# A change to a kernel

A Trainium2 kernel in raw Bass. Each change is traced through the code before it is run; then its result is given, and at the end why.

## The inputs

The reference program's inputs, by name, type and shape:

~~~text
x: float32 [4, 1024, 256]
ctx_1024: float32 [4, 154, 256]
mask_1x1xSxS2_bk0: bool [1, 1, 1024, 154]
L0_xattn_Wq: float32 [256, 256]
L0_xattn_Wk: float32 [256, 256]
L0_xattn_Wv: float32 [256, 256]
L0_xattn_Wo: float32 [256, 256]
L0_xattn_bo: float32 [256]
L0_ffn_weight: float32 [256, 256]
L0_ffn_bias: float32 [256]
~~~

## The kernel

This version passes the check below. Parts that the changes do not touch are left out, as marked.

~~~python
from contextlib import ExitStack
import concourse.bass as bass
from concourse import mybir
ALU = mybir.AluOpType
ACT = mybir.ActivationFunctionType
X = mybir.AxisListType.X
XY = mybir.AxisListType.XY
F32 = mybir.dt.float32
F16 = mybir.dt.float16
BF16 = mybir.dt.bfloat16
F8 = mybir.dt.float8e4
I32 = mybir.dt.int32
U8 = mybir.dt.uint8
RMAX = bass.bass_isa.ReduceOp.max
P = 128
H = 16
DK = 16
NP = H // 2
G = H // 4
T = 4
R = P * T
LW = 32
KR = 97 + H
KM = 97
NEG = -60000.0
EPS = 1e-5
RS = 64.0
SB = 2
MB = 3
ZX = 10
ZX_0 = 7
ZC = 14
LAG = 3
NU = T * NP
EARLY = 26
WITH = (2, 2, 3, 2, 1, 2, 1, 3, 1, 2, 3, 2, 5, 2, 1, 0, 0, 0, 0, 0)
WITH_0 = (0, 1, 2, 2, 2, 2, 1, 3, 1, 5, 3, 2, 2, 3, 2, 1, 0, 0, 0, 0)
MZ = 15
CH = 5
NC = G * CH
def units(with_z, z, part=0, parts=1):
    lo, n = sum(with_z[:z]), with_z[z]
    return range(lo + n * part // parts, lo + n * (part + 1) // parts)
def at(k, per, plus=0):
    return k[0] * (2 * per) + (k[1] * per + plus)
def ahead(k, d):
    n = k[1] + d
    return (k[0] + n // 2, n % 2)
def first(k, d=0):
    return isinstance(k[0], int) and 2 * k[0] + k[1] - d < 0
def xattn_ffn(nc, x, ctx, mask, wq, wk, wv, wo, bo, wf, bf, out):
    B, S, D = x.shape
    SK = ctx.shape[1]
    C = D // P
    L = SK - P
    KP = P + LW
    CT = SK // 2
    NB = B * S // R
    VB = H * LW + G * P
    ST = S // R
    assert D == C * P and D == H * DK and 0 < L <= LW and ST == 2 and CT * 2 == SK and NB == 2 * B
    x_rows = x.rearrange("b (s p t) c -> (b s) p t c", p=P, t=T)
    out_rows = out.rearrange("b (s p t) c -> (b s) p t c", p=P, t=T)
    mask_rows = mask.rearrange("a h (s p t) k -> p s t (a h k)", p=P, t=T)
    q_dram = nc.dram_tensor("q_dram", (2, 2, D, R), F16, kind="Internal").ap()
    k_dram = nc.dram_tensor("k_dram", (2, D, B * KP), F16, kind="Internal").ap()
    s_dram = nc.dram_tensor("s_dram", (H * R,), F32, kind="Internal").ap()
    r_dram = nc.dram_tensor("r_dram", (2, H * R), F16, kind="Internal").ap()
    with ExitStack() as stack:
        def sb(name, shape, dt):
            return stack.enter_context(nc.sbuf_tensor(name, shape, dt))
        def sem(name):
            return stack.enter_context(nc.semaphore(name))
# ... lines 74 to 88 left out
        v_now = sb("v_now", [P, VB], F32)
        mask_in = sb("mask_in", [P, ST * T, SK], U8)
        row_keep = sb("row_keep", [P, ST * T], F32)
        col_part = sb("col_part", [P, SK], F32)
# ... lines 93 to 112 left out
        o_t = sb("o_t", [P, 2, G, R], F32)
# ... lines 114 to 122 left out
        x1 = sb("x1", [P, T, D], F32)
# ... lines 124 to 126 left out
        rs_c = sb("rs_c", [P, 2, T], F32)
        xq = sb("xq", [P, T, D], F8)
        xq_t = sb("xq_t", [P, C, R], BF16)
        x1_bf = sb("x1_bf", [P, T, D], F32)
        ff = sb("ff", [P, T, D], F16)
        y = sb("y", [P, 2, T, D], F32)
        raw = p_t[:].rearrange("p a c r -> p (a c r)")
        NW = C * D
        w_raw = raw[:, 0:4 * NW].rearrange("p (i o n) -> p i o n", i=4, o=C)
# ... lines 136 to 140 left out
        ctx_in = y[0:CT].rearrange("p a t c -> p (a t) c")
# ... lines 142 to 144 left out
        ctx_t = spare[:, 0:C * B * SK].rearrange("p (c k) -> p c k", c=C)
        keep = spare[:, C * B * SK:C * B * SK + ST * T * SK].rearrange("p (t k) -> p t k", k=SK)
        ps = stack.enter_context(nc.psum_tensor("ps", [P, 8, 512], F32))
        SC, OB, MX, GP = 0, SB, SB + 1, SB + 1 + MB
# ... lines 149 to 152 left out
        ctx_in_s = sem("ctx_in_s")
        w_in = [sem(f"w_in{i}") for i in range(5)]
# ... lines 155 to 208 left out
        pv_done = sem("pv_done")
        ot_out = sem("ot_out")
        a_in = [sem("a_in0"), sem("a_in1")]
        sums_sent = sem("sums_sent")
# ... lines 213 to 224 left out
        lnc_pool = sem("lnc_pool")
        xq_ready = sem("xq_ready")
        xqt_done = sem("xqt_done")
        xqt_out = sem("xqt_out")
        x1bf_ready = sem("x1bf_ready")
        ff_done = sem("ff_done")
        ff_out = sem("ff_out")
        y_ready = sem("y_ready")
# ... lines 233 to 236 left out
            sem(f"past_{e}") for e in ("sp", "pool", "act", "dve", "pe"))
        LAST = (B - 1, 1)
        block = stack.enter_context(nc.Block())
        @block.sync
        def _(sp):
            def load_x_a(k):
                if not first(k, 2):
                    sp.wait_ge(xn_ready, at(k, 1, -1))
                sp.sem_inc(past_sp, 1)
                sp.dma_start(x_a[:, k[1]], x_rows[bass.ds(at(k, 1), 1)].rearrange("s p t c -> p (s t) c")
                             ).then_inc(x_a_in[k[1]], 16)
            def send_q(k):
                sp.wait_ge(qhi_out, at(k, C, C))
                sp.wait_ge(qlo_out, at(k, C, C))
                for n, part in enumerate((q_hi, q_lo)):
                    sp.dma_start(q_dram[k[1], n].rearrange("(c p) r -> p c r", p=P), part[:]).then_inc(q_sent, 16)
            def stack_q(k, half):
                sp.wait_ge(q_sent, at(k, 32, 32))
                if not first(k, 2):
                    sp.sem_inc(past_sp, 1)
                    sp.wait_ge(sc_done, at(k, NC, (half - 3) * NC // 2))
                for n, part in enumerate((0, 0, 1)):
                    sp.dma_start(q_st[32 * n:32 * n + 32, k[1], 4 * half:4 * half + 4],
                                 q_dram[k[1], part].rearrange("(p d) r -> d p r", d=32)[:, 4 * half:4 * half + 4]
                                 ).then_inc(q_stacked[k[1]][half], 16)
            def stack_m(k):
                sp.wait_ge(mt_out, at(k, 1, 1))
                sp.dma_start(q_st[KM:KR, k[1]], m_t[:, None, :].to_broadcast([H, NP, R])).then_inc(m_stacked[k[1]], 16)
            def outputs(k, g):
                sp.wait_ge(ot_out, at(k, G, g + 1))
                if g == 0 and not first(k, 2):
                    sp.sem_inc(past_sp, 1)
                    sp.wait_ge(at_ready, at(k, C, -C))
                sp.dma_start(a_raw[64 * (g % 2):64 * (g % 2) + 64, k[1], g // 2], o_t[0:P:2, k[1], g]
                             ).then_inc(a_in[k[1]], 16)
            def gather_sums(k):
                sp.wait_ge(ot_out, at(k, G, G))
                sp.dma_start(s_dram.rearrange("(g i r) -> i g r", i=4, r=R), o_t[1:P:32, k[1]]
                             ).then_inc(sums_sent, 16)
                sp.wait_ge(sums_sent, at(k, 16, 16))
                if not first(k, 1):
                    sp.sem_inc(past_sp, 1)
                    sp.wait_ge(recip, at(k, 1))
                sp.dma_start(sums[:, :], s_dram.rearrange("(p w) -> p w", p=P)).then_inc(sums_in, 16)
            def send_reciprocals(k):
                sp.wait_ge(rs_split, at(k, 2, 2))
                sp.dma_start(r_dram.rearrange("i (p w) -> p i w", p=P), rs_16[:]).then_inc(rs_sent, 16)
                sp.wait_ge(rs_sent, at(k, 16, 16))
                if not first(k, 1):
                    sp.sem_inc(past_sp, 1)
                    sp.wait_ge(rs_spread, at(k, C))
                sp.dma_start(rs_row[:, :], r_dram.rearrange("i (h r) -> (i h) r", r=R)).then_inc(rsrow_in, 16)
            def keys_of(b):
                return k_all[:].rearrange("r p s b k -> r (p s) (b k)")[:, :, bass.ds(b * KP, KP)]
            def half_of(keys, half):
                return keys[:, NP * half:NP * half + NP]
            def k_max_for(b, half):
                sp.dma_start(half_of(k_max[:].rearrange("r p s k -> r (p s) k"), half), half_of(keys_of(b), half)
                             ).then_inc(kmax_in[half], 16)
            def k_now_for(b, half):
                sp.dma_start(half_of(k_now[:].rearrange("r p s k -> r (p s) k"), half), half_of(keys_of(b), half)
                             ).then_inc(know_in[half], 16)
            def v_now_for(b, half):
                W = VB // 4
                sp.dma_start(v_now[:].rearrange("p (m n) -> p m n", m=2)[:, :, W * half:W * half + W],
                             v_all[:].rearrange("p b (m n) -> p (b m) n", m=2)[:, bass.ds(b * 2, 2),
                                                                              W * half:W * half + W]
                             ).then_inc(vnow_in[half], 16)
            sp.dma_start(mask_in[:, :, :].rearrange("p (s t) k -> p s t k", s=ST), mask_rows
                         ).then_inc(mask_in_s, 16)
            load_x_a((0, 0))
            sp.dma_start(w_raw[:, 0], wq.rearrange("(o p) n -> p o n", p=P)).then_inc(w_in[0], 16)
            load_x_a((0, 1))
            sp.wait_ge(one_made, 1)
            sp.dma_start(q_st[KM - 1:KM].rearrange("c i p r -> c (i p) r"),
                         one_row[0:1, None, :].to_broadcast([1, 2 * NP, R])).then_inc(q_ones, 16)
            sp.dma_start(q_st[KM:KR, 0, 0:NP // 2], one_row[:, None, :].to_broadcast([H, NP // 2, R])
                         ).then_inc(q_ones, 16)
            sp.dma_start(bo_all[:, :], bass.AP(bo.tensor, 0, [[0, P], [1, D]])).then_inc(bias_in, 16)
            sp.dma_start(bf_all[:, :], bass.AP(bf.tensor, 0, [[0, P], [1, D]])).then_inc(bias_in, 16)
            sp.wait_ge(k_ones_made, 1)
            sp.wait_ge(k_zeroed, 2)
            sp.dma_start(k_max[KM:KR].rearrange("r p s k -> r (p s) k"), k_ones).then_inc(ones_sent, 16)
            for b in range(B):
                sp.dma_start(k_all[KM:KR, :, :, b].rearrange("r p s k -> r (p s) k"), k_ones).then_inc(ones_sent, 16)
            sp.wait_ge(khi_out, 2 * C)
            sp.wait_ge(klo_out, 2 * C)
            for n, part in enumerate((k_hi, k_lo)):
                sp.dma_start(k_dram[n].rearrange("(c p) k -> p c k", p=P),
                             part[:].rearrange("p c b k -> p c (b k)")).then_inc(k_sent, 16)
            sp.wait_ge(k_sent, 32)
            for s in range(2):
                for n, part in enumerate((0, 1, 0)):
                    row = 32 * n + DK * s
                    sp.dma_start(k_max[row:row + DK, :, s],
                                 k_dram[part].rearrange("(p s d) k -> s d p k", s=2, d=DK)[s][:, :, 0:KP]
                                 ).then_inc(kmax_built, 16)
            sp.wait_ge(neg_made, 1)
            sp.dma_start(k_max[KM - 1:KM].rearrange("r p s k -> r (p s) k"),
                         bass.AP(neg_row[:].tensor, 0, [[KP, 1], [0, NP * 2], [1, KP]])).then_inc(kmax_built, 16)
            stack_q((0, 0), 0)
            stack_q((0, 0), 1)
            for s in range(2):
                for n, part in enumerate((0, 1, 0)):
                    row = 32 * n + DK * s
                    sp.dma_start(k_all[row:row + DK, :, s].rearrange("r p b k -> r p (b k)"),
                                 k_dram[part].rearrange("(p s d) k -> s d p k", s=2, d=DK)[s]).then_inc(k_built, 16)
            sp.dma_start(k_all[KM - 1:KM].rearrange("r p s b k -> r (p s b) k"),
                         bass.AP(neg_row[:].tensor, 0, [[KP, 1], [0, B * NP * 2], [1, KP]])).then_inc(k_built, 16)
            sp.wait_ge(k_built, 16 * 7)
            sp.wait_ge(ones_sent, 16 * (1 + B))
            for k in ((1, 0), (1, 1)):
                load_x_a(k)
            k_now_for(0, 0)
            sp.wait_ge(v_built, 2 + 4)
            sp.wait_ge(v_ones, 5)
            v_now_for(0, 0)
            send_q((0, 1))
            sp.wait_ge(q_ones, 32)
            sp.wait_ge(mhalf_out, 1)
            sp.dma_start(q_st[KM:KM + H // 2, 0, 0:NP // 2], m_t[0:H // 2, None, :].to_broadcast([H // 2, NP // 2, R])
                         ).then_inc(mhalf_stacked, 16)
            stack_q((0, 1), 0)
            k_now_for(0, 1)
            v_now_for(0, 1)
            stack_q((0, 1), 1)
            sp.wait_ge(mt_out, 1)
            sp.dma_start(q_st[KM:KR, 0, NP // 2:NP], m_t[:, None, :].to_broadcast([H, NP // 2, R])
                         ).then_inc(m_stacked[0], 16)
            def step(k, more=2, back=True):
                j, n, a = ahead(k, -1), ahead(k, 1), ahead(k, 2)
                if more > 1 and not first(k, 2):
                    load_x_a(a)
                if more > 0 and not first(k, 1):
                    stack_q(n, 1)
                if back and k[1] == 0:
                    sp.wait_ge(sc_done, at(k, NC))
                    sp.sem_inc(past_sp, 1)
                    k_now_for(k[0], 1)
                if back:
                    outputs(j, 3)
                    gather_sums(j)
                if back and k[1] == 0:
                    sp.wait_ge(pv_done, at(k, G))
                    sp.sem_inc(past_sp, 1)
                    v_now_for(k[0], 1)
                outputs(k, 0)
                if back:
                    send_reciprocals(j)
                if more > 1 and k[1] == 0:
                    sp.wait_ge(max_done, at(n, NU, NU // 2))
                    sp.sem_inc(past_sp, 1)
                    k_max_for(a[0], 0)
                if more > 0 and k[1] == 1:
                    sp.wait_ge(sc_done, at(k, NC, NC // 2))
                    sp.sem_inc(past_sp, 1)
                    k_now_for(n[0], 0)
                if more > 1:
                    send_q(a)
                outputs(k, 1)
                if more > 0 and k[1] == 1:
                    sp.wait_ge(pv_done, at(k, G, G // 2))
                    sp.sem_inc(past_sp, 1)
                    v_now_for(n[0], 0)
                if more > 0:
                    stack_m(n)
                if more > 1:
                    stack_q(a, 0)
                if more > 1 and k[1] == 0:
                    sp.wait_ge(max_done, at(n, NU, NU))
                    sp.sem_inc(past_sp, 1)
                    k_max_for(a[0], 1)
                outputs(k, 2)
            step((0, 0), back=False)
            step((0, 1))
            with sp.Fori(1, B - 1) as h:
                step((h, 0))
                step((h, 1))
            step((B - 1, 0), more=1)
            step(LAST, more=0)
            outputs(LAST, 3)
            gather_sums(LAST)
            send_reciprocals(LAST)
            for u in range(C):
                sp.wait_ge(y_last, u + 1)
                sp.dma_start(out_rows[NB - 1, :, 2 * u:2 * u + 2], y[:, 1, 2 * u:2 * u + 2]).then_inc(last_stored, 16)
            sp.wait_ge(last_stored, 16 * C)
        @block.gpsimd
        def _(pool):
# ... lines 426 to 434 left out
            def ln_a(k):
# ... lines 436 to 441 left out
                pool.wait_ge(lna_pool, at(k, 3, 2))
                nc.gpsimd.tensor_tensor(rs_a[:, 2], rs_a[:, 1], ve_a[:, 1], ALU.mult).then_inc(lna_pool, 1)
                pool.wait_ge(lna_pool, at(k, 3, 3))
                if not first(k, 1):
# ... lines 446 to 451 left out
            def load_x_c(k):
                if not first(k, 2):
                    pool.wait_ge(xbo_ready, at(k, 1, -1))
                    pool.sem_inc(past_pool, 1)
                pool.dma_start(x_c[:, k[1]], x_rows[bass.ds(at(k, 1), 1)].rearrange("s p t c -> p (s t) c")
                               ).then_inc(x_c_in[k[1]], 16)
            def residual(k):
                pool.wait_ge(bias_in, 32)
                pool.wait_ge(x_c_in[k[1]], at((k[0], 0), 8, 16))
                if not first(k, 1):
                    pool.wait_ge(x1_ready, at(k, C))
                nc.gpsimd.tensor_tensor(x_bo[:], x_c[:, k[1]], bo_all[:, None, :].to_broadcast([P, T, D]),
                                        ALU.add).then_inc(xbo_ready, 1)
            def ln_c(k):
                pool.wait_ge(lnc_stats, at(k, 1, 1))
                if not first(k, 1):
                    pool.wait_ge(xq_ready, at(k, T))
                nc.gpsimd.tensor_tensor(rs_c[:, 0], ve_c[:, 0], half[:, :], ALU.pow).then_inc(lnc_pool, 1)
                pool.wait_ge(lnc_pool, at(k, 2, 1))
                nc.gpsimd.tensor_tensor(rs_c[:, 1], rs_c[:, 0], ve_c[:, 1], ALU.mult).then_inc(lnc_pool, 1)
            def add_bias(k):
                pool.wait_ge(x1_ready, at(k, C, C))
                if not first(k, 1):
                    pool.wait_ge(y_ready, at(k, 1, 1))
                nc.gpsimd.tensor_tensor(x1_bf[:], x1[:], bf_all[:, None, :].to_broadcast([P, T, D]), ALU.add
                                        ).then_inc(x1bf_ready, 1)
            def finish(k):
                pool.wait_ge(x1bf_ready, at(k, 1, 1))
                pool.wait_ge(ff_out, at(k, C, C))
                nc.gpsimd.tensor_tensor(y[:, k[1]], x1_bf[:], ff[:], ALU.add).then_inc(y_ready, 1)
                pool.wait_ge(y_ready, at(k, 1, 2))
                pool.sem_inc(past_pool, 1)
                pool.dma_start(out_rows[bass.ds(at(k, 1), 1)].rearrange("s p t c -> p (s t) c"), y[:, k[1]]
                               ).then_inc(stored[k[1]], 16)
# ... lines 486 to 506 left out
            def step(k, more=2, back=2):
                if more > 1:
                    ln_a(ahead(k, 2))
                load_x_c(k)
                if back > 1:
                    finish(ahead(k, -2))
                if back > 0:
                    residual(ahead(k, -1))
                    ln_c(ahead(k, -1))
                    add_bias(ahead(k, -1))
                if back > 1:
                    i = ahead(k, -2)
                    pool.wait_ge(stored[i[1]], at((i[0], 0), 8, 16))
            step((0, 0), back=0)
            step((0, 1), back=1)
            with pool.Fori(1, B - 1) as h:
                step((h, 0))
                step((h, 1))
            step((B - 1, 0), more=1)
            step(LAST, more=0)
            residual(LAST)
            ln_c(LAST)
            finish(ahead(LAST, -1))
            add_bias(LAST)
            pool.wait_ge(stored[0], 16 * B)
            pool.wait_ge(stored[1], 16 * (B - 1))
        @block.scalar
        def _(act):
            act.dma_start(w_raw[:, 1], wk.rearrange("(o p) n -> p o n", p=P)).then_inc(w_in[1], 16)
            act.dma_start(ctx_in, ctx.rearrange("b (u r) c -> r (b u) c", u=2)).then_inc(ctx_in_s, 16)
            for i, w in ((2, wv), (3, wo)):
                act.dma_start(w_raw[:, i], w.rearrange("(o p) n -> p o n", p=P)).then_inc(w_in[i], 16)
            act.dma_start(wf_raw, wf.rearrange("(o p) n -> p o n", p=P)).then_inc(w_in[4], 16)
            def evacuate(n, dst, src):
                act.wait_ge(pro_pe, n)
                nc.scalar.activation(dst, src, ACT.Copy).then_inc(pro_act, 1)
            def weight_out(n, i, bank):
                evacuate(n, w_t[:, i].rearrange("p c n -> p (c n)"), ps[:, bank])
            act.wait_ge(pool_const, 3)
            nc.scalar.activation(k_ones, ident[0:H, 0:H, None].to_broadcast([H, H, KP]), ACT.Copy
                                 ).then_inc(k_ones_made, 1)
            weight_out(1, 1, 0)
            for n in range(4):
                c, s = n // 2, n % 2
                evacuate(2 + n, ctx_t[:, c, s * 2 * SK:(s + 1) * 2 * SK], ps[:, 1 + n, 0:2 * SK])
            weight_out(6, 0, 5)
            for n in range(2 * C):
                c, s = n // 2, n % 2
                act.wait_ge(kt_done, n + 1)
                nc.scalar.activation(k_hi[:, c, 2 * s:2 * s + 2, 0:SK],
                                     ps[:, n, 0:2 * SK].rearrange("p (b k) -> p b k", b=2), ACT.Copy
                                     ).then_inc(khi_out, 1)
            def x_transposed(k):
                for c in range(C):
                    act.wait_ge(xt_done, at(k, C, c + 1))
                    if not first(k, 1) and c == 0:
                        act.wait_ge(q_done, at(k, C))
                    nc.scalar.activation(xn_t[:, c], ps[:, GP + c], ACT.Copy).then_inc(xt_out, 1)
            def q_high(k, c):
                act.wait_ge(q_done, at(k, C, c + 1))
                if not first(k, 1) and c == 0:
                    act.wait_ge(q_sent, at(k, 32))
                nc.scalar.activation(q_hi[:, c], ps[:, GP + c], ACT.Copy).then_inc(qhi_out, 1)
            def max_transposed(k):
                act.wait_ge(mt_done, at(k, 1, 1))
                if not first(k, 1):
                    j = ahead(k, -1)
                    act.wait_ge(m_stacked[j[1]], at((j[0], 0), 8, 16))
                nc.scalar.activation(m_t[:, :], ps[0:H, MX + NU % MB], ACT.Copy).then_inc(mt_out, 1)
            def exps(k, n):
                g = n // CH
                if n % CH == 0 and (not first(k, 1) or g >= 2):
                    act.wait_ge(pv_done, at(k, G, g - 1))
                act.wait_ge(sc_done, at(k, NC, n + 1))
                nc.scalar.activation(p_t[:, g % 2, n % CH], ps[:, SC + n % SB], ACT.Exp, scale=DK ** -0.5
                                     ).then_inc(exp_done, 1)
            def heads_out(k, g):
                act.wait_ge(pv_done, at(k, G, g + 1))
                if g == 0 and not first(k, 2):
                    act.wait_ge(a_in[k[1]], at((k[0], 0), 8 * G))
                    act.wait_ge(sums_sent, at(k, 16, -16))
                nc.scalar.activation(o_t[:, k[1], g], ps[:, OB], ACT.Copy).then_inc(ot_out, 1)
            def quantised_transposed(k):
                for c in range(C):
                    act.wait_ge(xqt_done, at(k, C, c + 1))
                    nc.scalar.activation(xq_t[:, c], ps[:, GP + c], ACT.Copy).then_inc(xqt_out, 1)
            def layer_out(k):
                for u in range(C):
                    act.wait_ge(ff_done, at(k, C, u + 1))
                    if not first(k, 1) and u == 0:
                        act.wait_ge(y_ready, at(k, 1, 1))
                    nc.scalar.activation(ff[:, 2 * u:2 * u + 2].rearrange("p t c -> p (t c)"), ps[:, GP + u],
                                         ACT.Copy).then_inc(ff_out, 1)
            def quantise(k, t):
                if t == 0:
                    act.wait_ge(lnc_pool, at(k, 2, 2))
                    act.sem_inc(past_act, 1)
                nc.scalar.activation(xq[:, t], x1[:, t], ACT.Identity, bias=rs_c[:, 1, t:t + 1],
                                     scale=rs_c[:, 0, t:t + 1], saturate=False).then_inc(xq_ready, 1)
            x_transposed((0, 0))
            weight_out(7, 2, 4)
            weight_out(8, 3, 5)
            for c in range(C):
                q_high((0, 0), c)
# ... lines 611 to 623 left out
            x_transposed((0, 1))
            for c in range(C):
                q_high((0, 1), c)
            act.wait_ge(mhalf_done, 1)
            nc.scalar.activation(m_t[0:H // 2, :], ps[0:H // 2, SC], ACT.Copy).then_inc(mhalf_out, 1)
            def step(k, more=2, back=2):
                i, j, n, a = ahead(k, -2), ahead(k, -1), ahead(k, 1), ahead(k, 2)
                zx = ZX if back > 1 else ZX_0
                for z in range(NC):
                    exps(k, z)
                    if z == 2 and back == 1 and first(k, 2):
                        act.wait_ge(wf_done, 1)
                        nc.scalar.activation(wf_t[:].rearrange("p c n -> p (c n)"), wf_ps, ACT.Copy
                                             ).then_inc(wf_out, 1)
                    if z == 1 and back == 0:
                        act.wait_ge(mhalf_stacked, 16)
                        max_transposed(k)
                    if z == 2 and back > 0:
                        heads_out(j, G - 1)
                    if z in (0, 1, 2, 3) and back > 1:
                        quantise(i, z)
                    if z == 5 and back > 1:
                        quantised_transposed(i)
                    if z == 7 and back > 1:
                        layer_out(i)
                    if z % CH == 2 and z > CH:
                        heads_out(k, z // CH - 1)
                    if z == zx and more > 1:
                        x_transposed(a)
                    if z in (zx + 2, zx + 3) and more > 1:
                        q_high(a, z - zx - 2)
                    if z == MZ and more > 0:
                        max_transposed(n)
            step((0, 0), back=0)
            step((0, 1), back=1)
            with act.Fori(1, B - 1) as h:
                step((h, 0))
                step((h, 1))
            step((B - 1, 0), more=1)
            step(LAST, more=0)
            heads_out(LAST, G - 1)
            for t in range(T):
                quantise(ahead(LAST, -1), t)
            quantised_transposed(ahead(LAST, -1))
            layer_out(ahead(LAST, -1))
            for t in range(T):
                quantise(LAST, t)
            quantised_transposed(LAST)
            layer_out(LAST)
        @block.vector
        def _(dve):
            def row_stats(src, stats, done, t):
                nc.vector.bn_stats(stats[:, t], src[:, t]).then_inc(done, 1)
            def row_moments(k, stats, mv, done):
                for t in range(T):
                    dve.wait_ge(done, at(k, 2 * T, t + 1))
                    dve.sem_inc(past_dve, 1)
                    nc.vector.bn_aggr(mv[:, t], stats[:, t]).then_inc(done, 1)
                dve.wait_ge(done, at(k, 2 * T, 2 * T))
            def stats_a(k, t):
                if t == 0:
                    dve.wait_ge(x_a_in[k[1]], at((k[0], 0), 8, 16))
                row_stats(x_a[:, k[1]], st_a, lna_dve, t)
            def moments_a(k):
                row_moments(k, st_a, mv_a, lna_dve)
                if not first(k, 1):
                    dve.wait_ge(lna_pool, at(k, 3))
                nc.vector.tensor_scalar(ve_a[:, 0], mv_a[:, :, 1], EPS, None, ALU.add)
                nc.vector.tensor_scalar(ve_a[:, 1], mv_a[:, :, 0], -1.0, None, ALU.mult
                                        ).then_inc(lna_stats, 1)
            def q_low(k, c):
                dve.wait_ge(qhi_out, at(k, C, c + 1))
                if not first(k, 1) and c == 0:
                    dve.wait_ge(q_sent, at(k, 32))
                nc.vector.tensor_tensor(q_lo[:, c], ps[:, GP + c], q_hi[:, c], ALU.subtract
                                        ).then_inc(qlo_out, 1)
            def maxima(k, u):
                if u == 0 and not first(k, 1):
                    dve.wait_ge(mt_done, at(k, 1))
                p, t = u // T, u % T
                dve.wait_ge(max_done, at(k, NU, u + 1))
                nc.vector.tensor_reduce(m_neg[:, t, 2 * p:2 * p + 2],
                                        ps[:, MX + u % MB, 0:2 * SK].rearrange("p (s k) -> p s k", s=2),
                                        X, ALU.max, negate=True).then_inc(max_red, 1)
            def reciprocals(k):
                dve.wait_ge(sums_in, at(k, 16, 16))
                nc.vector.reciprocal(rsum[:, :], sums[:, :]).then_inc(recip, 1)
                dve.wait_ge(recip, at(k, 1, 1))
                if not first(k, 1):
                    dve.wait_ge(rs_sent, at(k, 16))
                nc.vector.tensor_copy(rs_16[:, 0], rsum[:, :]).then_inc(rs_split, 1)
                dve.wait_ge(rs_split, at(k, 2, 1))
                nc.vector.tensor_tensor(rs_16[:, 1], rsum[:, :], rs_16[:, 0], ALU.subtract).then_inc(rs_split, 1)
            def normalise(k):
                dve.wait_ge(a_in[k[1]], at((k[0], 0), 8 * G, 16 * G))
                if not first(k, 1):
                    dve.wait_ge(wo_done, at(k, C))
                for c in range(C):
                    dve.wait_ge(rs_spread, at(k, C, c + 1))
                    nc.vector.tensor_tensor(a_t[:, c], ps[:, GP + c], a_raw[:, k[1], c], ALU.mult
                                            ).then_inc(at_ready, 1)
            def add_residual(k, u):
                dve.wait_ge(xbo_ready, at(k, 1, 1))
                dve.wait_ge(wo_done, at(k, C, u + 1))
                if u == 0 and not first(k, 1):
                    dve.wait_ge(x1bf_ready, at(k, 1))
                nc.vector.tensor_tensor(x1[:, 2 * u:2 * u + 2].rearrange("p t c -> p (t c)"), ps[:, GP + u],
                                        x_bo[:, 2 * u:2 * u + 2].rearrange("p t c -> p (t c)"), ALU.add
                                        ).then_inc(x1_ready, 1)
            def stats_c(k, t):
                if t % 2 == 0:
                    dve.wait_ge(x1_ready, at(k, C, t // 2 + 1))
                    dve.sem_inc(past_dve, 1)
                row_stats(x1, st_c, lnc_dve, t)
            def moments_c(k):
                row_moments(k, st_c, mv_c, lnc_dve)
                if not first(k, 1):
                    dve.wait_ge(lnc_pool, at(k, 2))
                nc.vector.tensor_scalar(ve_c[:, 0], mv_c[:, :, 1], EPS, None, ALU.add)
                nc.vector.tensor_scalar(ve_c[:, 1], mv_c[:, :, 0], -1.0, None, ALU.mult
                                        ).then_inc(lnc_stats, 1)
            def quantise_weight():
                dve.wait_ge(w_in[4], 16)
                nc.vector.tensor_scalar(wf_small, wf_raw, 240.0, -240.0, ALU.min, ALU.max)
                nc.vector.tensor_scalar(wf_big, wf_raw, 448.0, -448.0, ALU.min, ALU.max).then_inc(wf_dve, 1)
# ... lines 749 to 752 left out
                dve.wait_ge(wf_dve, 2)
                nc.vector.tensor_scalar(wf_big, wf_8[:, 1], 2.0, None, ALU.mult).then_inc(wf_dve, 1)
                dve.wait_ge(wf_dve, 3)
                nc.vector.tensor_tensor(wf_big, wf_big, wf_8[:, 0], ALU.subtract)
                nc.vector.tensor_tensor(wf_small, wf_raw, wf_raw, ALU.mult).then_inc(wf_dve, 1)
                dve.wait_ge(wf_dve, 4)
                nc.vector.tensor_scalar(wf_small, wf_small, 256.0, None, ALU.is_ge).then_inc(wf_dve, 1)
                dve.wait_ge(wf_dve, 5)
                nc.vector.tensor_tensor(wf_small, wf_small, wf_big, ALU.mult).then_inc(wf_dve, 1)
                dve.wait_ge(wf_dve, 6)
                nc.vector.tensor_tensor(wf_q, wf_8[:, 0], wf_small, ALU.add).then_inc(wf_dve, 1)
            nc.vector.memset(k_hi[:, :, :, SK:KP], 0.0)
            nc.vector.memset(k_lo[:, :, :, SK:KP], 0.0)
# ... lines 766 to 788 left out
            dve.wait_ge(mask_pool, 1)
            nc.vector.memset(neg_row[:, SK:KP], NEG)
            nc.vector.tensor_scalar(neg_row[:, 0:SK], col_keep[0:1, :], -NEG, NEG, ALU.mult, ALU.add
                                    ).then_inc(neg_made, 1)
            nc.vector.tensor_tensor(keep, keep, col_keep[:, None, :].to_broadcast([P, ST * T, SK]),
                                    ALU.subtract).then_inc(mask_dve, 1)
            dve.wait_ge(mask_dve, 4)
            nc.vector.tensor_reduce(own_part[:, :], keep, XY, ALU.min, negate=True).then_inc(mask_dve, 1)
            nc.vector.tensor_scalar(mask_own[:, :, 0:SK], keep, -NEG, None, ALU.mult).then_inc(mask_dve, 1)
            for c in range(C):
                q_low((0, 0), c)
# ... lines 800 to 808 left out
            def step(k, more=2, back=2):
                j, n, a = ahead(k, -1), ahead(k, 1), ahead(k, 2)
                zx = ZX if back > 1 else ZX_0
                for z in range(NC):
                    if z == 0 and not back:
                        for u in range(EARLY, NU):
                            maxima(k, u)
                    for u in units(WITH if back > 1 else WITH_0, z) if more > 0 else ():
                        maxima(n, u)
                    zs = zx - 8 if back > 1 else 0
                    if zs <= z < zs + T and more > 1:
                        stats_a(a, z - zs)
                        if z == zs + T - 1:
                            moments_a(a)
                    if z == 8 and back:
                        reciprocals(j)
                    if z in (zx + 2, zx + 3) and more > 1:
                        q_low(a, z - zx - 2)
                    if z == ZC and back and more > 0:
                        normalise(j)
                    if z in (ZC + 1, ZC + 2) and back and more > 0:
                        u = z - ZC - 1
                        add_residual(j, u)
                        for t in (2 * u, 2 * u + 1):
                            stats_c(j, t)
                    if z == ZC + 3 and back and more > 0:
                        moments_c(j)
            step((0, 0), back=0)
            step((0, 1), back=1)
            with dve.Fori(1, B - 1) as h:
                step((h, 0))
                step((h, 1))
            step((B - 1, 0), more=1)
            step(LAST, more=0)
            for k in (ahead(LAST, -1), LAST):
                normalise(k)
                for u in range(C):
                    if k == LAST and u == 0:
                        dve.wait_ge(xq_ready, T * (NB - 1))
                    add_residual(k, u)
                    for t in (2 * u, 2 * u + 1):
                        stats_c(k, t)
                    if k != LAST and u == 0:
                        reciprocals(LAST)
                moments_c(k)
            dve.wait_ge(x1bf_ready, NB)
            for u in range(C):
                dve.wait_ge(ff_out, C * (NB - 1) + u + 1)
                nc.vector.tensor_tensor(y[:, 1, 2 * u:2 * u + 2], x1_bf[:, 2 * u:2 * u + 2], ff[:, 2 * u:2 * u + 2],
                                        ALU.add).then_inc(y_last, 1)
        @block.tensor
        def _(pe):
            pe.wait_ge(pool_const, 3)
            def transpose_weight(i, bank):
                pe.wait_ge(w_in[i], 16)
                for c in range(C):
                    for o in range(C):
                        last = nc.tensor.transpose(ps[:, bank, c * D + o * P:c * D + o * P + P],
                                                   w_raw[:, i, o, c * P:c * P + P], ident[:, :])
                last.then_inc(pro_pe, 1)
            transpose_weight(1, 0)
            pe.wait_ge(ctx_in_s, 16)
            for n in range(4):
                c, s = n // 2, n % 2
                for t in range(4):
                    last = nc.tensor.transpose(ps[:, 1 + n, t * CT:(t + 1) * CT],
                                               ctx_in[:, 4 * s + t, c * P:c * P + P], ident[0:CT, 0:CT])
                last.then_inc(pro_pe, 1)
            transpose_weight(0, 5)
            def transpose_x(k):
                pe.wait_ge(xn_ready, at(k, 1, 1))
                if not first(k, 4):
                    pe.wait_ge(ff_out, at(k, C, -3 * C))
                elif not first(k, 3):
                    pe.wait_ge(wf_out, 1)
                elif not first(k, 1):
                    pe.wait_ge(qlo_out, at(k, C))
                for c in range(C):
                    for t in range(T):
                        last = nc.tensor.transpose(ps[:, GP + c, t * P:t * P + P],
                                                   xn[:, t, c * P:c * P + P], ident[:, :])
                    last.then_inc(xt_done, 1)
            def project_q(k, c, parts=(0, 1)):
                if c == 0 and 0 in parts:
                    pe.wait_ge(xt_out, at(k, C, C))
                if c == 0 and first(k, 1):
                    pe.wait_ge(pro_act, 6)
                for i in parts:
                    last = nc.tensor.matmul(ps[:, GP + c], w_t[:, 0, i, c * P:c * P + P], xn_t[:, i],
                                            start=i == 0, stop=i == C - 1)
                if C - 1 in parts:
                    last.then_inc(q_done, 1)
            def transpose_m(k):
                pe.wait_ge(max_red, at(k, T * NP, T * NP))
                for t in range(T):
                    last = nc.tensor.transpose(ps[0:H, MX + NU % MB, t * P:t * P + P], m_neg[:, t], ident[:, :])
                last.then_inc(mt_done, 1)
            def write_out(own):
                def row_scores(k, u):
# ... lines 908 to 921 left out
                    elif u >= MB:
                        pe.wait_ge(max_red, at(k, NU, u - MB + 1))
                    dst = ps[:, MX + u % MB, 0:2 * SK]
                    last = nc.tensor.matmul(dst, q_st[0:KM, k[1], p, t * P:t * P + P],
                                            k_max[0:KM, p, :, 0:SK], start=True, stop=not own)
                    if own:
                        last = nc.tensor.matmul(
                            dst, ident16[:, :],
                            mask_own[:, T * k[1] + t, None, 0:SK].to_broadcast([P, 2, SK]),
                            start=False, stop=True)
                    last.then_inc(max_done, 1)
# ... lines 933 to 956 left out
                def values(k, n):
                    g, c = n // CH, n % CH
                    if c == 0:
                        if not first(k, 1) or g > 0:
                            pe.wait_ge(ot_out, at(k, G, g))
                        if g % 2 == 0:
                            pe.wait_ge(vnow_in[g // 2], at((k[0], 0), 8, 16))
# ... lines 964 to 968 left out
                    else:
                        nc.tensor.matmul(ps[:, OB], v_now[:, H * LW + g * P:H * LW + (g + 1) * P],
                                         p_t[:, g % 2, c], start=False, stop=True).then_inc(pv_done, 1)
                def spread_reciprocals(k, emptied, count):
                    if first(k, 1):
                        pe.wait_ge(spread_made, 1)
                    pe.wait_ge(rsrow_in, at(k, 16, 16))
                    pe.wait_ge(emptied, count)
                    for c in range(C):
                        nc.tensor.matmul(ps[:, GP + c], spread[:, c], rs_row[:, :], start=True, stop=True
                                         ).then_inc(rs_spread, 1)
                def output(k, u):
                    if u == 0:
                        pe.wait_ge(at_ready, at(k, C, C))
                    for t in (2 * u, 2 * u + 1):
                        for c in range(C):
                            last = nc.tensor.matmul(ps[:, GP + u, (t % 2) * D:(t % 2 + 1) * D],
                                                    a_t[:, c, t * P:t * P + P], w_t[:, 3, c, :],
                                                    start=c == 0, stop=c == C - 1)
                    last.then_inc(wo_done, 1)
                def transpose_xq(k):
                    pe.wait_ge(xq_ready, at(k, T, T))
                    pe.sem_inc(past_pe, 1)
                    for c in range(C):
                        for t in range(T):
                            last = nc.tensor.matmul(ps[:, GP + c, t * P:t * P + P], xq[:, t, c * P:c * P + P],
                                                    ident8[:, :], start=True, stop=True)
                        last.then_inc(xqt_done, 1)
                def layer(k):
                    pe.wait_ge(xqt_out, at(k, C, C))
                    for u in range(C):
                        for t in (2 * u, 2 * u + 1):
                            for c in range(C):
                                last = nc.tensor.matmul(ps[:, GP + u, (t % 2) * D:(t % 2 + 1) * D],
                                                        xq_t[:, c, t * P:t * P + P], wf_t[:, c, :],
                                                        start=c == 0, stop=c == C - 1)
                        last.then_inc(ff_done, 1)
                def step(k, more=2, back=2):
                    i, j, n, a = ahead(k, -2), ahead(k, -1), ahead(k, 1), ahead(k, 2)
                    zx = ZX if back > 1 else ZX_0
                    for z in range(NC):
                        scores(k, z)
                        if z == 0 and back == 0:
                            for u in range(EARLY, NU):
                                row_scores(k, u)
                        if z == 1 and back == 0:
                            transpose_m(k)
                        def search(part):
                            for u in units(WITH if back > 1 else WITH_0, z, part, 3) if more > 0 else ():
                                row_scores(n, u)
                        search(0)
                        if z == 5 and back > 1:
                            transpose_xq(i)
                        if z == 7 and back > 1:
                            layer(i)
                        if z == zx and more > 1:
                            transpose_x(a)
                        if z in (zx + 2, zx + 3) and more > 1:
                            project_q(a, z - zx - 2, (0,))
                        search(1)
                        if z in (zx + 2, zx + 3) and more > 1:
                            project_q(a, z - zx - 2, (1,))
                        search(2)
                        if more > 0 and z == MZ:
                            transpose_m(n)
                        if z == ZC and back > 0 and more > 0:
                            if more > 1:
                                spread_reciprocals(j, qlo_out, at(a, C, C))
                            else:
                                spread_reciprocals(j, ff_out, at(j, C))
                        if z in (ZC + 1, ZC + 2) and back > 0 and more > 0:
                            output(j, z - ZC - 1)
                        if z == 2 and back == 1 and first(k, 2):
                            pe.wait_ge(wf_dve, 7)
                            pe.wait_ge(qlo_out, at(n, C, C))
                            for c in range(C):
                                for o in range(C):
                                    last = nc.tensor.transpose(wf_ps[:, c * D + o * P:c * D + o * P + P],
                                                               wf_q[:, o, c * P:c * P + P], identb[:, :])
                            last.then_inc(wf_done, 1)
                        for v in {LAG % CH: (), (LAG + 1) % CH: (z - LAG - 1, z - LAG)}.get(z % CH, (z - LAG,)):
                            if v >= 0:
                                values(k, v)
                            elif back > 0:
                                values(j, NC + v)
# ... lines 1054 to 1073 left out
                for k, emptied, count in ((ahead(LAST, -1), ff_out, C * (NB - 2)), (LAST, x1_ready, C * (NB - 1))):
                    spread_reciprocals(k, emptied, count)
                    for u in range(C):
                        output(k, u)
                pe.wait_ge(x1_ready, C * NB)
                for k in (ahead(LAST, -1), LAST):
                    if k == LAST:
                        pe.wait_ge(ff_out, C * (NB - 1))
                    transpose_xq(k)
                    layer(k)
# ... lines 1084 to 1122 left out
_OUT = ((4, 1024, 256), "float32")
_INS = ["x", "ctx_1024", "mask_1x1xSxS2_bk0", "L0_xattn_Wq", "L0_xattn_Wk", "L0_xattn_Wv", "L0_xattn_Wo",
        "L0_xattn_bo", "L0_ffn_weight", "L0_ffn_bias"]
def kernel(**inputs):
# ... lines 1127 to 1132 left out
    for name in _INS:
        a = _np.ascontiguousarray(inputs[name])
        arrays[f"in_{name}_dram"] = a
        args.append(nc.dram_tensor(f"in_{name}_dram", a.shape, _mybir.dt.from_np(a.dtype), kind="ExternalInput").ap())
    dt = _mybir.dt.from_np(_np.dtype(_OUT[1]))
    args.append(nc.dram_tensor("out_dram", _OUT[0], dt, kind="ExternalOutput").ap())
# ... lines 1139 to 1142 left out
~~~

## The check

Each version is built for the chip and then run in the instruction-level simulator with its race detector on. The run must end, and the outputs must be finite and agree with the reference within bounds. A version can fail by a data race, a semaphore race, a deadlock, NaN or inf, wrong values, a read of memory that it has not written, or a refusal by the build. The simulator fills memory that was never written with NaN and refuses most reads of bytes that still belong to an earlier tile. The race detector takes semaphore waits and drains, with what follows from them, as order. Queue order serves between TensorE's matmuls and transposes, except in the row-tile case below; on another engine it does not order a compute instruction's write after an earlier compute instruction's read, whatever the distance. It also counts as data races, when nothing orders them, two engines on one PSUM bank and 32-partition quadrant, reads included; two matmuls from different row tiles of one tiling mode into one bank and quadrant; and two Pool instructions in which different Q7 cores both read or both write the same 16 partitions, the cores being counted from each operand's start partition. A wait on an engine's compute instruction covers its earlier compute instructions. Most reads of SBUF or PSUM bytes last written under another tensor's name are refused, padding included.

## Change 1, to the kernel above

~~~diff
--- before.py
+++ after.py
@@ -28,13 +28,13 @@
 SB = 2
 MB = 3
 ZX = 10
-ZX_0 = 7
+ZX_0 = 10
 ZC = 14
 LAG = 3
 NU = T * NP
 EARLY = 26
-WITH = (2, 2, 3, 2, 1, 2, 1, 3, 1, 2, 3, 2, 5, 2, 1, 0, 0, 0, 0, 0)
-WITH_0 = (0, 1, 2, 2, 2, 2, 1, 3, 1, 5, 3, 2, 2, 3, 2, 1, 0, 0, 0, 0)
+WITH = (1, 2, 3, 2, 1, 2, 1, 3, 1, 2, 3, 2, 5, 2, 2, 0, 0, 0, 0, 0)
+WITH_0 = (0, 0, 2, 2, 2, 2, 2, 3, 2, 2, 3, 2, 5, 3, 2, 0, 0, 0, 0, 0)
 MZ = 15
 CH = 5
 NC = G * CH
@@ -304,8 +304,8 @@
                              ).then_inc(vnow_in[half], 16)
             sp.dma_start(mask_in[:, :, :].rearrange("p (s t) k -> p s t k", s=ST), mask_rows
                          ).then_inc(mask_in_s, 16)
+            sp.dma_start(w_raw[:, 0], wq.rearrange("(o p) n -> p o n", p=P)).then_inc(w_in[0], 16)
             load_x_a((0, 0))
-            sp.dma_start(w_raw[:, 0], wq.rearrange("(o p) n -> p o n", p=P)).then_inc(w_in[0], 16)
             load_x_a((0, 1))
             sp.wait_ge(one_made, 1)
             sp.dma_start(q_st[KM - 1:KM].rearrange("c i p r -> c (i p) r"),
@@ -334,6 +334,7 @@
             sp.wait_ge(neg_made, 1)
             sp.dma_start(k_max[KM - 1:KM].rearrange("r p s k -> r (p s) k"),
                          bass.AP(neg_row[:].tensor, 0, [[KP, 1], [0, NP * 2], [1, KP]])).then_inc(kmax_built, 16)
+            load_x_a((1, 0))
             stack_q((0, 0), 0)
             stack_q((0, 0), 1)
             for s in range(2):
@@ -345,17 +346,15 @@
                          bass.AP(neg_row[:].tensor, 0, [[KP, 1], [0, B * NP * 2], [1, KP]])).then_inc(k_built, 16)
             sp.wait_ge(k_built, 16 * 7)
             sp.wait_ge(ones_sent, 16 * (1 + B))
-            for k in ((1, 0), (1, 1)):
-                load_x_a(k)
             k_now_for(0, 0)
             sp.wait_ge(v_built, 2 + 4)
             sp.wait_ge(v_ones, 5)
             v_now_for(0, 0)
-            send_q((0, 1))
             sp.wait_ge(q_ones, 32)
             sp.wait_ge(mhalf_out, 1)
             sp.dma_start(q_st[KM:KM + H // 2, 0, 0:NP // 2], m_t[0:H // 2, None, :].to_broadcast([H // 2, NP // 2, R])
                          ).then_inc(mhalf_stacked, 16)
+            send_q((0, 1))
             stack_q((0, 1), 0)
             k_now_for(0, 1)
             v_now_for(0, 1)
@@ -363,6 +362,7 @@
             sp.wait_ge(mt_out, 1)
             sp.dma_start(q_st[KM:KR, 0, NP // 2:NP], m_t[:, None, :].to_broadcast([H, NP // 2, R])
                          ).then_inc(m_stacked[0], 16)
+            load_x_a((1, 1))
             def step(k, more=2, back=True):
                 j, n, a = ahead(k, -1), ahead(k, 1), ahead(k, 2)
                 if more > 1 and not first(k, 2):
@@ -532,8 +532,8 @@
             pool.wait_ge(stored[1], 16 * (B - 1))
         @block.scalar
         def _(act):
+            act.dma_start(ctx_in, ctx.rearrange("b (u r) c -> r (b u) c", u=2)).then_inc(ctx_in_s, 16)
             act.dma_start(w_raw[:, 1], wk.rearrange("(o p) n -> p o n", p=P)).then_inc(w_in[1], 16)
-            act.dma_start(ctx_in, ctx.rearrange("b (u r) c -> r (b u) c", u=2)).then_inc(ctx_in_s, 16)
             for i, w in ((2, wv), (3, wo)):
                 act.dma_start(w_raw[:, i], w.rearrange("(o p) n -> p o n", p=P)).then_inc(w_in[i], 16)
             act.dma_start(wf_raw, wf.rearrange("(o p) n -> p o n", p=P)).then_inc(w_in[4], 16)
@@ -545,10 +545,10 @@
             act.wait_ge(pool_const, 3)
             nc.scalar.activation(k_ones, ident[0:H, 0:H, None].to_broadcast([H, H, KP]), ACT.Copy
                                  ).then_inc(k_ones_made, 1)
-            weight_out(1, 1, 0)
             for n in range(4):
                 c, s = n // 2, n % 2
-                evacuate(2 + n, ctx_t[:, c, s * 2 * SK:(s + 1) * 2 * SK], ps[:, 1 + n, 0:2 * SK])
+                evacuate(1 + n, ctx_t[:, c, s * 2 * SK:(s + 1) * 2 * SK], ps[:, 1 + n, 0:2 * SK])
+            weight_out(5, 1, 0)
             weight_out(6, 0, 5)
             for n in range(2 * C):
                 c, s = n // 2, n % 2
@@ -642,11 +642,11 @@
                         heads_out(j, G - 1)
                     if z in (0, 1, 2, 3) and back > 1:
                         quantise(i, z)
-                    if z == 5 and back > 1:
+                    if z == 5 and more > 0 and back > 1:
                         quantised_transposed(i)
-                    if z == 7 and back > 1:
+                    if z == 7 and more > 0 and back > 1:
                         layer_out(i)
-                    if z % CH == 2 and z > CH:
+                    if z % CH == 2 and z > CH and more > 0:
                         heads_out(k, z // CH - 1)
                     if z == zx and more > 1:
                         x_transposed(a)
@@ -661,12 +661,12 @@
                 step((h, 1))
             step((B - 1, 0), more=1)
             step(LAST, more=0)
-            heads_out(LAST, G - 1)
+            act.wait_ge(ff_done, C * (NB - 2))
             for t in range(T):
                 quantise(ahead(LAST, -1), t)
             quantised_transposed(ahead(LAST, -1))
             layer_out(ahead(LAST, -1))
-            for t in range(T):
+            for t in range(T // 2):
                 quantise(LAST, t)
             quantised_transposed(LAST)
             layer_out(LAST)
@@ -839,7 +839,25 @@
                 step((h, 0))
                 step((h, 1))
             step((B - 1, 0), more=1)
-            step(LAST, more=0)
+            def heads_out(g):
+                dve.wait_ge(pv_done, G * (NB - 1) + g + 1)
+                if g == 0:
+                    dve.wait_ge(a_in[1], 16 * G * (B - 1))
+                    dve.wait_ge(sums_sent, 16 * (NB - 2))
+                nc.vector.tensor_copy(o_t[:, 1, g], ps[:, OB]).then_inc(ot_out, 1)
+            for c in range(C):
+                dve.wait_ge(xqt_done, C * (NB - 3) + c + 1)
+                nc.vector.tensor_copy(xq_t[:, c], ps[:, GP + c]).then_inc(xqt_out, 1)
+            for u in range(C):
+                dve.wait_ge(ff_done, C * (NB - 3) + u + 1)
+                if u == 0:
+                    dve.wait_ge(y_ready, NB - 3 + 1)
+                nc.vector.tensor_copy(ff[:, 2 * u:2 * u + 2].rearrange("p t c -> p (t c)"), ps[:, GP + u]
+                                      ).then_inc(ff_out, 1)
+            heads_out(0)
+            reciprocals(ahead(LAST, -1))
+            for g in range(1, G):
+                heads_out(g)
             for k in (ahead(LAST, -1), LAST):
                 normalise(k)
                 for u in range(C):
@@ -851,6 +869,11 @@
                     if k != LAST and u == 0:
                         reciprocals(LAST)
                 moments_c(k)
+            dve.wait_ge(lnc_pool, 2 * NB)
+            dve.wait_ge(xqt_done, C * (NB - 1))
+            for t in range(T // 2, T):
+                nc.vector.tensor_scalar(xq[:, t], x1[:, t], rs_c[:, 0, t:t + 1], rs_c[:, 1, t:t + 1], ALU.mult, ALU.add,
+                                        saturate=False).then_inc(xq_ready, 1)
             dve.wait_ge(x1bf_ready, NB)
             for u in range(C):
                 dve.wait_ge(ff_out, C * (NB - 1) + u + 1)
@@ -866,7 +889,6 @@
                         last = nc.tensor.transpose(ps[:, bank, c * D + o * P:c * D + o * P + P],
                                                    w_raw[:, i, o, c * P:c * P + P], ident[:, :])
                 last.then_inc(pro_pe, 1)
-            transpose_weight(1, 0)
             pe.wait_ge(ctx_in_s, 16)
             for n in range(4):
                 c, s = n // 2, n % 2
@@ -874,6 +896,7 @@
                     last = nc.tensor.transpose(ps[:, 1 + n, t * CT:(t + 1) * CT],
                                                ctx_in[:, 4 * s + t, c * P:c * P + P], ident[0:CT, 0:CT])
                 last.then_inc(pro_pe, 1)
+            transpose_weight(1, 0)
             transpose_weight(0, 5)
             def transpose_x(k):
                 pe.wait_ge(xn_ready, at(k, 1, 1))
~~~

### Trace

1. The diff, hunk by hunk.
 - `ZX_0` 7→10, with new `WITH` and `WITH_0`: the schedule of row scores, q work and GP banks 6 and 7.
 - SP prologue: wq before x; `load_x_a((1, 0))` earlier, `load_x_a((1, 1))` later, `send_q((0, 1))` after the mhalf DMA.
 - ACT and PE prologue: ctx before wk, so `pro_pe`/`pro_act` are renumbered.
 - ACT `step`: with `more=0` it no longer copies xq_t, ff or LAST's heads.
 - ACT tail: `heads_out` removed, `wait_ge(ff_done, C * (NB - 2))` added, two of LAST's four `quantise` calls kept.
 - DVE: `step(LAST, more=0)` replaced by those copies; two xq rows quantised on DVE.
 - Constants: B=4, NB=8, C=2, G=4, NC=20, NU=32; LAST has index 7; SC banks 0-1, OB 2, MX 3-5, GP 6-7.

2. Unit tables. `WITH` running sums: 1,3,6,8,9,11,12,15,16,18,21,23,28,30,32. `WITH_0`: 0,0,2,4,6,8,10,13,15,17,20,22,27,30,32. Both reach 32 at z=14. `transpose_m(n)` at z=15 waits `max_red` for all 32, and DVE runs z=14's maxima ahead of `normalise`. A single unit splits 0,0,1 over the three searches, so none is lost.

3. `ZX_0 = 10`. Does the startup step still meet its GP chain? In step (0,1), index 1, a=(1,1), index 3: `transpose_x` at z=10 takes the `wf_out` branch, incremented by ACT at z=2. PE's z=2 transposes wait `qlo_out` 6, DVE's `q_low((1, 0))` at z=12,13 of step (0,0). Then `project_q` runs at 12,13 and `spread_reciprocals` at 14 waits `qlo_out` 8, incremented by DVE at z=12,13. At z=12 DVE runs five maxima before `q_low`; PE's searches only need those maxima, and ACT's `heads_out(k, 1)` at z=12 needs values 9, later in PE's same z. No cycle. SP's `send_q(a)` now waits until z=13, ahead of `outputs(k, 1)`; in steps 0 and 1 no `heads_out` waits on `a_in`, because `first(k, 2)` holds.

4. SP moves. `load_x_a((1, 0))` waits `xn_ready` 1 and `load_x_a((1, 1))` waits 2, so x_a's slots are free; both produce before `stats_a` at z=0 of steps (0,0) and (0,1). `load_x_a((1, 1))` sits behind `mt_out` 1, made at z=1 of step (0,0), before DVE needs it.
 Does holding `send_q((0, 1))` behind `mhalf_out` block? ACT's `q_high((0, 1), c)` waits `q_sent` 32 only, then copies m_t. `row_scores` of (0,1) starts at z=2, after mhalf; its own waits are left out. The printed lines give no loop.

5. Renumbered prologue. PE: ctx gives `pro_pe` 1-4, wk 5, wq 6. ACT: `evacuate(1 + n, ...)` waits 1-4 on banks 1-4, `weight_out(5, 1, 0)` bank 0, `weight_out(6, 0, 5)` bank 5. The pairs match. `project_q` waits `pro_act` 6. The K projection's wait is left out; a wait of 5 or 6 would cover all four ctx copies and wk in either order, and nothing printed shows a smaller one. The DMAs have a semaphore each, so issue order does not matter to them.

6. The removed `step(LAST, more=0)` on DVE. With more=0 there are no maxima, stats, q_low, normalise or residual; only `reciprocals(j)` at z=8 existed. The new code calls it for index 6. Nothing else is lost.

7. xq_t and ff on DVE for index 5. `xqt_done` waits 11,12; PE made them at z=5 after `xq_ready` 24, from ACT's `quantise(i, z)`, kept. Is xq_t free? The increment is on PE after layer(4), and a wait on an engine's compute instruction covers its earlier compute instructions. PE layer(5) waits `xqt_out` 12, all increments by then. The ff copies wait `ff_done` 11,12 and `y_ready` 6. `finish(k)` waits for its own increment as index+2, so 6 means finish(4) has read ff. The value equals `at(k, 1, 1)` for index 5. `finish(5)` waits `ff_out` 12. Later ACT's `layer_out` of index 6 waits `y_ready` 7, after finish(5), so 13 cannot be confused with 12.
 GP banks: PE next writes them in `spread_reciprocals` after `ff_out` 12, so DVE has left them.

8. Heads on DVE. ACT still runs `heads_out(j, G - 1)` at z=2: `ot_out` 28. PE's values(LAST, 0) waits 28 before overwriting OB, so `pv_done` 29 follows it and DVE's first read of bank 2 cannot meet ACT's. PE's next group waits `ot_out` 29. `a_in[1]` ≥ 16·4·3 = 192 is ACT's old value; `sums_sent` ≥ 96 equals 16·7−16. o_t[:, 1] was thus read by both DMAs for index 5.
 Does the DVE order hang? heads_out(0), then `reciprocals` of index 6 waits `sums_in` 112. SP's step(LAST) issues `outputs(j, 3)` and `gather_sums(j)` before `outputs(k, 0)`, needing only `ot_out` 28. `send_reciprocals(j)` comes after `outputs(k, 0)`, which needs 29, already given. heads_out(1..3) follow. PE reaches the second group at z=9, after layer at z=7. No cycle.

9. ACT waits dropped. `quantise` of index 6 overwrites xq, read by transpose_xq(5); formerly ACT's own `xqt_done` waits ordered this. `act.wait_ge(ff_done, C * (NB - 2))` is 12, a PE increment later than those transposes. `exps` has its own waits on `pv_done` and `sc_done`. xq_t for index 6 follows DVE's write through PE's `xqt_done` 13. Each lost order is replaced.

10. Split quantise of LAST. DVE waits `lnc_pool` 16 and `xqt_done` 14. The first orders rs_c's two Pool writes, and reaches back through `lnc_stats` to x1; the second says transpose_xq(6) finished reading xq. ACT's half waits `lnc_pool` 16 in `quantise` and 14 through `quantised_transposed`. The rows 0-1 and 2-3 are disjoint.
 `xq_ready`: PE waits 32, needing all four new increments. Pool's wait for 28 in `ln_c(LAST)` precedes `lnc_pool` 16, hence every one of them. DVE's 28 for `add_residual` precedes them too.
 Hang? PE runs transpose_xq(6) and layer(6) before needing 32; Pool's `ln_c(LAST)` precedes `finish` of index 6. DVE depends on neither LAST's ff nor y before this point.

11. Legality and value. DVE reads fp32 PSUM and writes fp32, bf16 and fp16 SBUF, one PSUM input. The new `tensor_scalar` has two fp32 [P,1] scalars, one dtype, as the Trainium skill's VectorE page asks; x·rs + (−mean·rs) is what ACT computes, with at most a last-bit fp32 difference before the fp8 cast. `saturate=False` is printed on ACTIVATE; on `tensor_scalar` no printed line uses it, and the Trainium skill does not say. It remains a small build risk.

12. Weighing. No race, hang or miscount was found on the printed lines. The riskiest new access is DVE's write of xq[:, 2:4] while ACT writes the other half; `dve.wait_ge(xqt_done, C * (NB - 1))` with the wait for 32 on PE closes it. The remaining doubt lies in the unseen K wait and the keyword. The forecast is a pass.

Verdict before the run: it passes the check (chance of passing: 83 in 100).

### Result

The version passed the check.

## Why change 1 passed

A near version failed with a data race:

~~~text
RaceCondition: Single-core race (core 0)
WRITE(xq) without proper synchronization with prior op READ(xq) which is PE instruction #1067, but this WRITE is only synchronized with PE instructions through #1064.
Prior Instruction I-6924 :  PE Matmult out=[dt.float32@ps_set+3328:[[4096, 128], [1, 128]]] in=[dt.float8e4@ident8_set:[[128, 128], [1, 128]], dt.float8e4@xq_set+512:[[1024, 128], [1, 128]]] start_tensor_calc=True stop_tensor_calc=True tile_size=(128, 128) tile_position=(0, 0) 
[cut]
~~~

From that version to this one:

~~~diff
--- before.py
+++ after.py
@@ -871,4 +871,5 @@
                 moments_c(k)
             dve.wait_ge(lnc_pool, 2 * NB)
+            dve.wait_ge(xqt_done, C * (NB - 1))
             for t in range(T // 2, T):
                 nc.vector.tensor_scalar(xq[:, t], x1[:, t], rs_c[:, 0, t:t + 1], rs_c[:, 1, t:t + 1], ALU.mult, ALU.add,
~~~

The easiest place to break is the new DVE write of rows 2 and 3 of `xq` for LAST. PE's `transpose_xq` of index 6 reads the same buffer shortly before. `dve.wait_ge(lnc_pool, 2 * NB)`, 16, does not cover that read. It orders Pool's two `rs_c` writes. Through `xq_ready` 28 it also orders ACT's writes for index 6, but no PE read of them. DVE's latest PE wait before it is `wo_done` 16. PE issues those `output` matmuls before its tail `transpose_xq` calls.

The near version shows this. Its message names a WRITE(xq) against PE's READ at `xq_set+512`. At 256 one-byte elements a row, that is row t=2, c=0. The write was ordered only through PE #1064, and the read is #1067. That fits the third transpose after the last `output` matmul, likely of index 6.

The one differing line, `dve.wait_ge(xqt_done, C * (NB - 1))`, waits for 14, the increment after the last transpose of index 6. By the check's stated rule, a wait on an engine's compute instruction covers its earlier compute instructions, so all those reads are ordered. ACT's half gets the same order from `quantised_transposed`, which waits for 13 and 14 before LAST's `quantise`.

On a chip. No chip run of this version is shown, and a pass in the simulator leaves that open.

The trace in hindsight. The forecast was right. Step 10 decided it, reading `xqt_done` 14 as the end of PE's reads for index 6.

Step 4, "waits `q_sent` 32 only", is false: `q_high((0, 1), c)` also waits `q_done` 3 and 4. Step 8, "needing only `ot_out` 28", is false: `gather_sums(j)` also waits `sums_sent` 112 and `recip` 6. Step 11, "at most a last-bit fp32 difference", is unproved: where the product is rounded before the add, cancellation can leave more.

Step 5's K wait and step 4's `row_scores` rested on left-out lines. The pass settles both for the simulator. It also shows that the build takes `saturate=False` on `tensor_scalar` and that the values stay within bounds.

To carry over. When part of a buffer's writes moves to another engine, check that the new writer's waits cover the old contents' last reader, as the DVE write of `xq` does with `xqt_done`; a wait on the producer of its scalars need not cover that read.
